# A change to a kernel

A Trainium2 kernel in raw Bass. Each change is traced through the code before it is run; then its result is given, and at the end why.

## The inputs

From the reference program:

~~~python
kernel_name = 'mk_gnn_preln_d4_gnn_r16_704b61'
~~~

The reference program's inputs, by name, type and shape:

~~~text
x: float32 [512, 512]
src: int32 [16384]
dst: int32 [16384]
edge_type_2: int32 [16384]
edge_weight: float32 [16384]
node_vec1: float32 [512, 1]
L0_gnn_W_gcn: float32 [2, 512, 512]
L0_gnn_b_gcn: float32 [2, 512]
L0_gnn_W_mlp: float32 [2, 512, 512]
L0_gnn_b_mlp: float32 [2, 512]
L1_gnn_f_w1: float32 [64, 16]
L1_gnn_f_b1: float32 [16]
L1_gnn_f_w2: float32 [16, 16]
L1_gnn_f_b2: float32 [16]
L1_gnn_s1_w: float32 [4, 16, 512]
L1_gnn_s1_b: float32 [4, 512]
L1_gnn_b1_w: float32 [4, 16, 512]
L1_gnn_b1_b: float32 [4, 512]
L1_gnn_wq: float32 [4, 512, 512]
L1_gnn_bq: float32 [4, 512]
L1_gnn_wk: float32 [4, 512, 512]
L1_gnn_bk: float32 [4, 512]
L1_gnn_wv: float32 [4, 512, 512]
L1_gnn_bv: float32 [4, 512]
L1_gnn_wo: float32 [4, 512, 512]
L1_gnn_bo: float32 [4, 512]
L1_gnn_s2_w: float32 [4, 16, 512]
L1_gnn_s2_b: float32 [4, 512]
L1_gnn_b2_w: float32 [4, 16, 512]
L1_gnn_b2_b: float32 [4, 512]
L1_gnn_m_w1: float32 [4, 512, 512]
L1_gnn_m_b1: float32 [4, 512]
L1_gnn_m_w2: float32 [4, 512, 512]
L1_gnn_m_b2: float32 [4, 512]
L2_gnn_W: float32 [512, 512]
L2_gnn_b: float32 [512]
L2_gnn_diffusion_weights: float32 [4]
L3_gnn_basis1: float32 [30, 512, 512]
L3_gnn_att1: float32 [2, 30]
L3_gnn_gate_w1: float32 [2, 512, 1]
L3_gnn_root1: float32 [512, 512]
L3_gnn_bias1: float32 [512]
L3_gnn_basis2: float32 [30, 512, 512]
L3_gnn_att2: float32 [2, 30]
L3_gnn_gate_w2: float32 [2, 512, 1]
L3_gnn_root2: float32 [512, 512]
L3_gnn_bias2: float32 [512]
~~~

## The kernel

This version passes the check below. Parts that the changes do not touch are left out, as marked.

~~~python
from contextlib import ExitStack
import concourse.bass as bass
from concourse import mybir
ALU = mybir.AluOpType
ACT = mybir.ActivationFunctionType
AX = mybir.AxisListType
F32 = mybir.dt.float32
F32R = mybir.dt.float32r
I32 = mybir.dt.int32
I16 = mybir.dt.int16
U8 = mybir.dt.uint8
P = 128
NODES = 512
D = 512
NT = NODES // P
# ... lines 16 to 23 left out
DH = D // HEADS
# ... lines 25 to 28 left out
BASES = 30
BSLOTS = 3
# ... lines 31 to 40 left out
STEPS = 3
RING = 7
EPS = 1e-5
SCALE = DH ** -0.5
# ... lines 45 to 47 left out
class Tiles:
    def __init__(self, names, base, banks=None):
        self.at = {n: j for j, n in enumerate(names)}
        self.base, self.n, self.banks = base, len(names), banks
        self.end = base + len(names)
    def bank(self, name):
        return self.banks[name] if self.banks else self.at[name] % RING
def l1_order():
# ... lines 56 to 68 left out
    o += [("M", m) for m in range(KT)] + [("X", t) for t in range(NT)]
    return o
def program(nc, x_d, src_d, dst_d, type_d, w_d, noise_d, l0, l1, l2, l3, out_d, mix_d, ct_d, x_s):
    top = ExitStack()
    with top:
        def sb(name, shape, dt=F32, ctx=top):
            return ctx.enter_context(nc.sbuf_tensor(name, shape, dt))
        def sem(name):
            return top.enter_context(nc.semaphore(name))
# ... lines 78 to 80 left out
        cnt = Tiles([("C", j) for j in range(NT)], n0.end)
        order1 = l1_order()
        n1 = Tiles(order1, cnt.end)
        assert n1.n % RING == 0
        PER = n1.n
        n2 = Tiles([("T", t) for t in range(4)] + [("A", k, t) for k in range(STEPS + 1) for t in range(4)],
# ... lines 87 to 92 left out
        hi0, e = highs([n for n in n0.at if n[0] != "H" or n[1] == 0], 0)
# ... lines 94 to 97 left out
        hi2, e = highs([n for n in n2.at if n[0] == "T" or n[1] < STEPS], HI1 + BLOCKS * PERH)
        hi3, e = highs([n for n in n3.at if n[0] in ("T", "Z") or (n[0] == "R" and n[1] == 0)], e)
        x = sb("x", [P, NT, D])
        mask = sb("mask", [P, NT, NODES])
        adj = sb("adj", [P, NT, NODES], U8)
        ident = sb("ident", [P, P])
# ... lines 104 to 113 left out
        rinv = sb("rinv", [P, NT])
# ... lines 115 to 122 left out
        dw = sb("dw", [P, STEPS + 1])
        rdw = sb("rdw", [P, STEPS, NT])
# ... lines 125 to 129 left out
        att = sb("att", [P, 2, 2 * BASES])
# ... lines 131 to 135 left out
        bas1 = sb("bas1", [P, BSLOTS, D])
# ... lines 137 to 147 left out
        Csum = sb("Csum", [P, NT, NODES], ctx=ec)
# ... lines 149 to 187 left out
        xn0 = mask
        slope, hv = mask[:, 0:2, :], mask[:, 2:4, :]
        dg = sb("dg", [P, 4, NT], ctx=ec)
        diag = sb("diag", [P, NT, P], ctx=ec)
        bas = sb("bas", [P, BSLOTS, D], ctx=ec)
        macc = sb("macc", [P, 2, D], ctx=ec)
        ec.close()
        c1 = ExitStack()
        xl = sb("xl", [P, NT, D], ctx=c1)
        yp = sb("yp", [P, NT, D], ctx=c1)
        probs_of = [yp, x]
        yT_h = sb("yT_h", [P, KT, NODES], F32R, ctx=c1)
        yT_l = sb("yT_l", [P, KT, NODES], F32R, ctx=c1)
        vm_h = sb("vm_h", [P, NT, D], F32R, ctx=c1)
        vm_l = sb("vm_l", [P, NT, D], F32R, ctx=c1)
        qk_h = sb("qk_h", [P, 2, NODES], F32R, ctx=c1)
        qk_l = sb("qk_l", [P, 2, NODES], F32R, ctx=c1)
        PT_h = sb("PT_h", [P, NT, NODES], F32R, ctx=c1)
        PT_l = sb("PT_l", [P, NT, NODES], F32R, ctx=c1)
        oT_h = sb("oT_h", [P, HEADS, NODES], F32R, ctx=c1)
        oT_l = sb("oT_l", [P, HEADS, NODES], F32R, ctx=c1)
        c1.close()
        cc = ExitStack()
        Cskip = sb("Cskip", [P, 3 * NT, NODES], ctx=cc)
        ctmp = [sb(f"ctmp{i}", [P, NODES], ctx=cc) for i in range(4)]
        rowsum = sb("rowsum", [P, 2, NT], ctx=cc)
        cc.close()
        cg.close()
        c2 = ExitStack()
        y2 = sb("y2", [P, NT, D], ctx=c2)
        y2T_h = sb("y2T_h", [P, KT, NODES], F32R, ctx=c2)
        y2T_l = sb("y2T_l", [P, KT, NODES], F32R, ctx=c2)
        adj_r = sb("adj_r", [P, NT, NODES], F32R, ctx=c2)
        cur_h = sb("cur_h", [P, 2, NT, D], F32R, ctx=c2)
        cur_l = sb("cur_l", [P, 2, NT, D], F32R, ctx=c2)
        acc2 = sb("acc2", [P, NT, D], ctx=c2)
        c2.close()
        c3 = ExitStack()
        Z_h = sb("Z_h", [P, 2, NT, D], F32R, ctx=c3)
        Z_l = sb("Z_l", [P, 2, NT, D], F32R, ctx=c3)
        C_h = sb("C_h", [P, 2, NT, NODES], F32R, ctx=c3)
        C_l = sb("C_l", [P, 2, NT, NODES], F32R, ctx=c3)
        hT_h = [sb("hT_h0", [P, KT, NODES], F32R, ctx=c3)]
# ... lines 231 to 249 left out
        tile_taken = sem("tile_taken")
# ... lines 251 to 259 left out
        pass_act = sem("pass_act")
        pass_dve = sem("pass_dve")
        ct_stored = sem("ct_stored")
        ct_loaded = sem("ct_loaded")
        basis_loaded = [sem(f"basis_loaded{s}") for s in range(BSLOTS)]
        basis_used = sem("basis_used")
        mix_stored = sem("mix_stored")
        quad_loaded = [sem(f"quad_loaded{s}") for s in range(2)]
        quad_used = sem("quad_used")
        set_taken = sem("set_taken")
        set_stored = sem("set_stored")
        emb_step = sem("emb_step")
        emb_act = sem("emb_act")
        deg_step = sem("deg_step")
        deg_act = sem("deg_act")
        deg_pool = sem("deg_pool")
        cnt_step = sem("cnt_step")
        cnt_act = sem("cnt_act")
        weight_loaded = [sem(f"weight_loaded{s}") for s in range(2)]
        weight_hi = sem("weight_hi")
        weight_lo = sem("weight_lo")
        ln_stats = sem("ln_stats")
        ln_mv = sem("ln_mv")
        ln_var = sem("ln_var")
        ln_rstd = sem("ln_rstd")
        ln_xn = sem("ln_xn")
        h0_hi = sem("h0_hi")
        h0_ready = sem("h0_ready")
        slope_ready = sem("slope_ready")
        leaky_ready = sem("leaky_ready")
        xl_ready = sem("xl_ready")
        cond_clear = sem("cond_clear")
        cond_loaded = sem("cond_loaded")
        cond_hi = sem("cond_hi")
        cond_ready = sem("cond_ready")
        braw_loaded = sem("braw_loaded")
# ... lines 296 to 301 left out
        l2_step = sem("l2_step")
# ... lines 303 to 314 left out
        def last_use(w):
            if w < W1:
                return n0.base + n0.at[(("U", "H")[w % 2], w // 2, 3)]
            if w < W2:
                i, j = divmod(w - W1, 6)
                return n1.base + i * PER + n1.at[(("v", "q", "k", "o", "M", "X")[j], 3)]
            if w == W2:
                return n2.base + n2.at[("A", 0, 3)]
            l, j = divmod(w - W3, 3)
            return n3.base + n3.at[("Z", l, j, 3) if j < 2 else ("R", l, 3)]
# ... lines 325 to 338 left out
        def _(sp):
# ... lines 340 to 348 left out
            for l in range(2):
                small(att[:, l, :], l3["att"][l].rearrange("(a r) b -> a (r b)", a=1).broadcast_to([P, 2 * BASES]))
                for i in range(QUADS):
                    c = SHIFTS - 1 + i * SHIFTS
                    small(att_shift[i * BASES:(i + 1) * BASES, l, c:c + SET_ROWS + 1:SET_ROWS], l3["att"][l].rearrange("r b -> b r"))
# ... lines 354 to 366 left out
            small(dw[:], l2["dw"].rearrange("(a d) -> a d", a=1).broadcast_to([P, STEPS + 1]))
# ... lines 368 to 385 left out
            def load_unit(t, q, s):
# ... lines 387 to 389 left out
                for i in range(QUADS):
                    src = l3["basis"][layer(t)][:, bass.ds(first + (q * (2 * PAIR) + (s * PAIR + i * apart)), PAIR), :]
                    sp.dma_start(quad[i * BASES:(i + 1) * BASES, s, :, :], src).then_inc(quad_loaded[s], 16)
# ... lines 393 to 399 left out
                        part, (first, apart) = (r * QUADS + i) * SHIFTS, first_row(t)
                        sp.dma_start(mix_d[layer(t), r, bass.ds(first + i * apart, SHIFTS), :], mixed[part:part + SHIFTS, :]
                                     ).then_inc(set_stored, 16)
            def bases(c, g):
                l, k = PIECES[c]
                for s in range(BSLOTS):
                    sp.wait_ge(basis_used, g * BSLOTS + (c * BASES + (s + 1)))
                    src = l3["basis"][l][bass.ds(g * BSLOTS + s, 1), k * P:(k + 1) * P, :]
                    sp.dma_start((bas, bas, bas1)[c][:, s, :], src.rearrange("a k n -> (a k) n")).then_inc(basis_loaded[s], 16)
            def store_mix(c):
                l, k = PIECES[c]
                sp.wait_ge(basis_used, c * BASES + (BASES + BSLOTS))
                sp.dma_start(mix_d[l, :, k * P:(k + 1) * P, :].rearrange("r p n -> p r n"), (macc, macc, macc1)[c][:]
                             ).then_inc(mix_stored, 16)
            GROUPS = BASES // BSLOTS
            groups = [(c, g) for c in range(2) for g in range(GROUPS)]
            def next_groups(count):
                for c, g in groups[:count]:
                    bases(c, g)
                    if g == GROUPS - 1:
                        store_mix(c)
                del groups[:count]
            pairs = [(t, q) for t in range(1, EARLY_SETS) for q in range(UNITS // 2)]
            def next_pair():
                load_pair(*pairs.pop(0))
            load_pair(0, 0)
            load_pair(0, 1)
            next_groups(1)
            load_pair(0, 2)
            load_pair(0, 3)
            next_groups(1)
            next_pair()
            store_set(0)
            next_pair()
            next_groups(1)
            next_pair()
            next_pair()
            next_groups(1)
            load_cond(0, 1, 1)
            next_pair()
            sp.wait_ge(pass_act, 2 * NT)
            sp.wait_ge(pass_dve, NT)
            for r in range(2):
                sp.dma_start(ct_d[r], CT[r][:]).then_inc(ct_stored, 16)
            store_set(1)
            for count in GROUPS_MID:
                next_groups(count)
                next_pair()
            for k, count in enumerate(GROUPS_0):
                next_groups(count)
                if k == 2:
                    store_set(2)
                next_pair()
            def load_biases(i):
                for j, name in enumerate(("bv", "bq", "bk", "bo", "m_b1", "m_b2")):
                    sp.dma_start(braw[2 * j:2 * j + 2, :], l1[name][bass.ds(i, 1)].broadcast_to([2, D])
                                 ).then_inc(braw_loaded, 16)
            def block_loads(i, nxt, last):
                t = i + EARLY_SETS
                load_cond(nxt, 0, i * 2 + 2)
                load_pair(t, 1)
                if not last:
                    sp.wait_ge(brow_ready, i + 1)
                    load_biases(nxt)
                load_pair(t, 2)
                load_cond(nxt, 1, i * 2 + 3)
                load_pair(t, 3)
                if last:
                    sp.wait_ge(tile_taken, n1.base + i * PER + n1.at[("PT", HEADS - 1, NT - 1)] + 1)
                    sp.dma_start(x[:], rows(x_s)).then_inc(x_loaded, 16)
                if not last:
                    load_pair(t + 1, 0)
                store_set(t)
            load_biases(0)
            sp.wait_ge(tile_taken, n0.end)
            sp.dma_start(rows(x_s), x[:]).then_inc(x_stored, 16)
            store_set(3)
            while pairs:
                next_groups(1)
                next_pair()
            next_groups(len(groups))
            load_pair(EARLY_SETS, 0)
            store_set(EARLY_SETS - 1)
            with sp.Fori(0, BLOCKS - 1) as i:
                block_loads(i, i + 1, False)
            block_loads(BLOCKS - 1, BLOCKS - 1, True)
            sp.wait_ge(tile_taken, n2.base)
            for q in range(UNITS // 2):
                load_pair(SETS - 1, q)
            for r in range(2):
                sp.dma_start(Cr[r][:], ct_d[r]).then_inc(ct_loaded, 16)
            store_set(SETS - 1)
            sp.wait_ge(set_stored, 16 * 2 * QUADS * SETS)
            with sp.Fori(0, GROUPS) as k:
                bases(2, k)
            store_mix(2)
            for t in range(NT):
                sp.wait_ge(tile_taken, n3.base + n3.at[("R", 1, t)] + 1)
                sp.dma_start(out_d[t * P:(t + 1) * P, :], x[:, t, :]).then_inc(out_stored, 16)
            sp.wait_ge(out_stored, 16 * NT)
        @block.gpsimd
        def _(pool):
            g = nc.gpsimd
            for clear in (att_shift, bias_raw, fw2, cb, craw, braw, ones, half, zero_l, minus_low, minus_loww, ident, quarter):
# ... lines 504 to 520 left out
            g.affine_select(out=ident[:], in_=ident[:], compare_op=ALU.not_equal, fill=1.0, base=0,
# ... lines 522 to 529 left out
                   ).then_inc(const_step, 1)
            pool.wait_ge(const_step, 5)
            g.iota(freq[FREQS:2 * FREQS, :], [[0, 1]], base=1, channel_multiplier=1, allow_small_or_imprecise_dtypes=True
                   ).then_inc(const_ready, 1)
            def low_weight(w, s, r):
                pool.wait_ge(weight_hi, w + 1)
                g.tensor_tensor(wl[s][:], wraw[r][:], wh[s][:].bitcast(F32), ALU.subtract).then_inc(weight_lo, 1)
            def inverse_root(n, t):
                pool.wait_ge(ln_var, n + 1)
                g.tensor_tensor(rstd[:, t:t + 1], ve[:, t:t + 1], half[:, 0:1], ALU.pow).then_inc(ln_rstd, 1)
            for w in range(2):
                low_weight(w, slot(w), w % 2)
            for t in range(NT):
                inverse_root(t, t)
            pool.wait_ge(deg_step, 1)
            g.tensor_tensor(dg[:, 2, :], dg[:, 1, :], half[:], ALU.pow).then_inc(deg_pool, 1)
            for w in range(2, W1 + 2):
                low_weight(w, slot(w), w % 2)
            for t in range(NT):
                inverse_root(NT + t, t)
            for t in range(NT):
                inverse_root(2 * NT + t, t)
            def block_lows(i, last):
                for j in (2, 3, 4):
                    low_weight(i * 6 + (W1 + j), j % 3, j % 2)
                for t in range(NT):
                    inverse_root(i * 8 + (12 + t), t)
                for j in (5, 6):
                    low_weight(i * 6 + (W1 + j), j % 3, j % 2)
                for t in range(NT):
                    inverse_root(i * 8 + (16 + t), t)
                if not last:
                    low_weight(i * 6 + (W1 + 7), 7 % 3, 7 % 2)
            with pool.Fori(0, BLOCKS - 1) as i:
                block_lows(i, False)
            block_lows(BLOCKS - 1, True)
# ... lines 566 to 574 left out
        def _(act):
            a = nc.scalar
            def high_weight(w, s, r, half_w, freed, following):
# ... lines 578 to 584 left out
                a.activation(wh[s][:], wraw[r][:], ACT.Copy).then_inc(weight_hi, 1)
# ... lines 586 to 595 left out
            def take_set(t):
# ... lines 597 to 599 left out
                a.activation(mixed[:], mix_ps[:], ACT.Copy).then_inc(set_taken, 1)
            def bank(T, name):
                return ring[:, T.bank(name), :]
            def high(T, base, name, out, func=ACT.Copy, **kw):
                act.wait_ge(tile_ready, base + (T.at[name] + 1))
# ... lines 605 to 609 left out
            act.wait_ge(tile_ready, pre.base + pre.at["tab"] + 1)
            a.activation(whiT[:], ring[:, pre.bank("tab"), 3 * P:4 * P], ACT.Copy).then_inc(whi_ready, 1)
# ... lines 612 to 614 left out
            def turn(m, q, bits):
                with act.If(((bits >> q) & 1) > 0):
                    for u in range(BODY):
# ... lines 618 to 620 left out
                        for r in range(1, scaled_by_act(u)):
                            last = a.activation(ohd[:, s, r, :], ohd[:, s, 0, :].bitcast(F32), ACT.Copy,
# ... lines 623 to 626 left out
            for m in range(NT):
# ... lines 628 to 635 left out
                a.activation(CT[1][:, m, :], edge_ps[m][2], ACT.Copy).then_inc(pass_act, 1)
                a.activation(Araw[:, m, :], edge_ps[m][0], ACT.Copy).then_inc(pass_act, 1)
# ... lines 638 to 640 left out
                if m == 1:
                    act.wait_ge(tile_taken, pre.base + pre.at["z1"] + 1)
# ... lines 643 to 648 left out
            for m in range(NT):
                act.wait_ge(deg_step, 7 + m)
                a.activation(An_h[:, m, :], Araw[:, m, :], ACT.Copy).then_inc(deg_act, 1)
            for l in range(2):
# ... lines 653 to 655 left out
                hw((2, 4)[l])
                if l == 0:
                    take_set(2)
                for m in range(KT):
                    high(n0, n0.base, ("U", l, m), u_[:, m, :])
                hw((3, 5)[l])
                if l == 1:
                    take_set(3)
                for t in range(NT):
                    act.wait_ge(tile_ready, n0.base + n0.at[("H", l, t)] + 1)
                    if t >= 2 or l:
                        act.wait_ge(leaky_ready, 4 * l + t - 1)
                    a.activation(slope[:, t % 2, :], bank(n0, ("H", l, t)), ACT.Copy, scale=0.01).then_inc(slope_ready, 1)
                    if l == 0:
                        act.wait_ge(leaky_ready, t + 1)
                        a.activation(hb_h[1][:, t, :], hv[:, t % 2, :], ACT.Copy).then_inc(hi_ready, 1)
            for j in range(NT):
                act.wait_ge(cnt_step, CNT * j + 2)
                a.activation(ctmp[3][:], ctmp[1][:], ACT.Ln).then_inc(cnt_act, 1)
            take_set(EARLY_SETS - 1)
            act.wait_ge(mix_stored, 16 * 2)
            def block_highs(i, last):
                b = i * PER + n1.base
                def hi(name, out, func=ACT.Copy):
                    high(n1, b, name, out, func)
                def hwi(j, freed):
                    if last:
                        hw(W1 + 6 * i + j)
                    else:
                        high_weight(i * 6 + (W1 + j), j % 3, j % 2, i * 3 + (W1 // 2 + j // 2), freed,
                                    block_weight(i + (j + 1) // 6, (j + 1) % 6))
                def after(name):
                    return b + (n1.at[name] + 1)
                def exps(h):
                    pr = probs_of[h % 2]
                    for j in range(NT):
                        act.wait_ge(tile_taken, after(("s", h, j)))
                        a.activation(pr[:, j, :], pr[:, j, :], ACT.Exp, bias=nmin[:, h % 2, j:j + 1], scale=-1.0,
                                     accum_out=rsum[:, h % 2, j:j + 1]).then_inc(exp_ready, 1)
# ... lines 695 to 710 left out
                def scale_probs(h):
                    act.wait_ge(rden_ready, i * (2 * HEADS) + (2 * h + 2))
                    pr = probs_of[h % 2]
                    for j in range(NT):
                        a.activation(pr[:, j, :], pr[:, j, :], ACT.Copy, scale=rden[:, h % 2, j:j + 1]).then_inc(probs_ready, 1)
# ... lines 716 to 759 left out
            for k in range(1, STEPS):
                hw(W3 + k - 1)
                for t in range(NT):
                    high(n2, n2.base, ("A", k, t), cur_h[:, k % 2, t, :], ACT.Identity, scale=rinv[:, t:t + 1])
# ... lines 764 to 767 left out
            for r in range(2):
                a.activation(C_h[:, r, :, :], Cr[r][:], ACT.Copy).then_inc(c_hi, 1)
            for t in range(NT):
                high(n3, n3.base, ("T", t), hT_h[0][:, :, t * P:(t + 1) * P])
            for l in range(2):
                act.wait_ge(tile_ready, n3.base + n3.at[("g", l)] + 1)
# ... lines 774 to 788 left out
        def _(dve):
# ... lines 790 to 794 left out
            def ready(T, base, name):
                dve.wait_ge(tile_ready, base + (T.at[name] + 1))
            def taken(T, base, name):
                dve.wait_ge(tile_taken, base + (T.at[name] + 1))
            def low(T, base, name, hi_count, out, hi, func=None, scalar=None):
# ... lines 800 to 803 left out
                if func is None:
                    v.tensor_tensor(out, src, f(hi), ALU.subtract).then_inc(tile_taken, 1)
                else:
                    v.scalar_tensor_tensor(out, src, scalar, f(hi), func, ALU.subtract).then_inc(tile_taken, 1)
# ... lines 808 to 811 left out
            def norm_stats(src, t, n):
# ... lines 813 to 817 left out
                v.tensor_scalar(ve[:, t:t + 1], mv[:, t, 1:2], EPS, None, ALU.add).then_inc(ln_var, 1)
            def normalise(out, src, t, n):
                dve.wait_ge(ln_rstd, n + 1)
                v.tensor_scalar(out, src, mv[:, t, 0:1], rstd[:, t:t + 1], ALU.subtract, ALU.mult).then_inc(ln_xn, 1)
# ... lines 822 to 830 left out
            v.scalar_tensor_tensor(turn_of[:, 2, :], turn_of[:, 0, :], BODY - 1.0, turn_of[:, 1, :], ALU.is_le, ALU.mult
                                   ).then_inc(table_ready, 1)
            dve.wait_ge(table_ready, 5)
            v.reduce_max(tile_hit[:], hit[:], AX.X).then_inc(table_ready, 1)
            dve.wait_ge(table_ready, 6)
            v.tensor_tensor(turn_hit[:], tile_hit[:].unsqueeze(2).broadcast_to([P, NT, TURNS]),
                            turn_of[:, 2, :].unsqueeze(1).broadcast_to([P, NT, TURNS]), ALU.mult).then_inc(table_ready, 1)
# ... lines 838 to 842 left out
            v.tensor_tensor(wloT[:], tab[:, 3 * P:4 * P], f(whiT[:]), ALU.subtract).then_inc(tile_taken, 1)
            ready(pre, pre.base, "flag")
            v.scalar_tensor_tensor(turn_hit[:].rearrange("p m q -> p (m q)"), bank(pre, "flag")[:, 0:NT * TURNS], 1.0,
                                   pow2[:].rearrange("p m q -> p (m q)"), ALU.min, ALU.mult).then_inc(tile_taken, 1)
            taken(pre, pre.base, "flag")
            v.reduce_sum(bits_f[:], turn_hit[:], AX.X).then_inc(table_ready, 1)
            dve.wait_ge(table_ready, 9)
            v.tensor_copy(turn_bits[:], bits_f[:]).then_inc(flags_ready, 1)
            def selectors_and_angles():
                v.tensor_scalar(selv[:, 1, :, :], selv[:, 0, :, :], 0.0, None, ALU.is_ge).then_inc(sel_step, 1)
                dve.wait_ge(sel_step, 1)
                v.scalar_tensor_tensor(sel[:].rearrange("p a b -> p (a b)"), selv[:, 0, :, :].rearrange("p a b -> p (a b)"), 1.0,
                                       selv[:, 1, :, :].rearrange("p a b -> p (a b)"), ALU.is_le, ALU.mult).then_inc(sel_step, 1)
                v.tensor_scalar(rowno[:], rowno[:], 1, None, ALU.bitwise_and).then_inc(sel_step, 1)
                dve.wait_ge(sel_step, 3)
                v.tensor_scalar(minus_odd[:], rowno[:], -1.0, None, ALU.mult).then_inc(sel_step, 1)
# ... lines 859 to 862 left out
                v.scalar_tensor_tensor(bias_rows[:], f(bias_rows[:]), minus_odd[:], bias_raw[:], ALU.mult, ALU.add).then_inc(sel_step, 1)
                v.tensor_tensor(gwl[:], gw[:], f(gwh[:]), ALU.subtract).then_inc(sel_step, 1)
                v.tensor_scalar(noise[:], noise[:], freq[:], 1.0 / PERIOD, ALU.mult, ALU.mult).then_inc(emb_step, 1)
                dve.wait_ge(emb_step, 1)
                v.tensor_scalar(noise[:], noise[:], quarter[:], None, ALU.add).then_inc(emb_step, 1)
                dve.wait_ge(emb_step, 2)
                v.tensor_scalar(rnd[:], noise[:], MAGIC, MAGIC, ALU.add, ALU.subtract).then_inc(emb_step, 1)
                dve.wait_ge(emb_step, 3)
                v.tensor_tensor(noise[:], noise[:], rnd[:], ALU.subtract).then_inc(emb_step, 1)
            def silu_argument():
                ready(pre, pre.base, "z1")
                v.tensor_scalar(sil[1][:], bank(pre, "z1")[0:COND, :], fb1[:], None, ALU.add).then_inc(tile_taken, 1)
            def silu():
                dve.wait_ge(emb_act, 2)
                v.tensor_scalar(sil[0][:], sil[0][:], 1.0, None, ALU.add).then_inc(emb_step, 1)
                dve.wait_ge(emb_step, 5)
                v.reciprocal(sil[0][:], sil[0][:]).then_inc(emb_step, 1)
                dve.wait_ge(emb_step, 6)
                v.tensor_tensor(sil[0][:], sil[0][:], sil[1][:], ALU.mult).then_inc(emb_step, 1)
            def stack_conditioning():
                xn_c = selv[:, 0, 0:NT, :].rearrange("p a b -> p (a b)")
                ready(pre, pre.base, "z2")
                v.tensor_scalar(xn_c, bank(pre, "z2"), cb[:], None, ALU.add).then_inc(tile_taken, 1)
                taken(pre, pre.base, "z2")
                v.tensor_copy(stk[:], xn_c).then_inc(emb_step, 1)
                dve.wait_ge(emb_step, 8)
                v.scalar_tensor_tensor(stk[:], f(stk[:]), minus_low[:], xn_c, ALU.mult, ALU.add).then_inc(emb_step, 1)
            def split_cond(n, count):
                dve.wait_ge(cond_loaded, count * 128 + 128)
                v.tensor_copy(cond[:, 2 * n:2 * n + 2, :], craw[:]).then_inc(cond_hi, 1)
                dve.wait_ge(cond_hi, count + 1)
                v.scalar_tensor_tensor(cond[:, 2 * n:2 * n + 2, :], f(cond[:, 2 * n:2 * n + 2, :]), minus_loww[:], craw[:],
                                       ALU.mult, ALU.add).then_inc(cond_ready, 1)
            v.engine_nop().then_inc(basis_used, BSLOTS)
            def mix_at(c, g, s):
                n = c * BASES + g * BSLOTS + s
                dve.wait_ge(basis_loaded[s], c * (16 * BASES // BSLOTS) + (g * 16 + 16))
                dve.wait_ge(basis_used, n + BSLOTS)
                pieces, sums = ((bas, macc), (bas, macc), (bas1, macc1))[c]
                for r in range(2):
                    k = r * BASES + g * BSLOTS + s
                    coef = att[:, PIECES[c][0], k:k + 1]
                    if g == s == 0:
                        if c and r == 0:
                            dve.wait_ge(mix_stored, 16 * c)
                        last = v.tensor_scalar(sums[:, r, :], pieces[:, s, :], coef, None, ALU.mult)
                    else:
                        last = v.scalar_tensor_tensor(sums[:, r, :], pieces[:, s, :], coef, sums[:, r, :], ALU.mult, ALU.add)
                last.then_inc(basis_used, 1)
            matrices = [(c, g, s) for c in range(len(PIECES)) for g in range(BASES // BSLOTS) for s in range(BSLOTS)]
            def mix(count):
                for c, g, s in matrices[:count]:
                    mix_at(c, g, s)
                del matrices[:count]
            def turn(m, q, bits):
                with dve.If(((bits >> q) & 1) > 0):
                    for u in range(BODY):
# ... lines 920 to 924 left out
                        for r in range(scaled_by_act(u), 4):
                            v.tensor_scalar(ohd[:, s, r, :], cols, dstT[:, e], scales[r][:, e], ALU.is_equal, ALU.mult)
# ... lines 927 to 931 left out
            dve.wait_ge(tile_taken, pre.base + 1)
# ... lines 933 to 940 left out
            for m in range(NT):
# ... lines 942 to 948 left out
                mix(BSLOTS)
                dve.wait_ge(pass_ready, m + 1)
                v.tensor_copy(Csum[:, m, :], edge_ps[m][1])
# ... lines 952 to 958 left out
            mix(MIX_MID[0])
            ready(mid, mid.base, "deg")
            v.tensor_copy(dg[:, 0, :], bank(mid, "deg")[:, 0:2 * NT:2]).then_inc(tile_taken, 1)
            taken(mid, mid.base, "deg")
# ... lines 963 to 967 left out
            mix(MIX_MID[1])
            dve.wait_ge(deg_pool, 1)
            v.scalar_tensor_tensor(dg[:, 3, :], dg[:, 0, :], 0.0, dg[:, 2, :], ALU.is_gt, ALU.mult).then_inc(deg_step, 1)
            dve.wait_ge(deg_step, 2)
            for j in range(NT):
                v.tensor_scalar(diag[:, j, :], ident[:], dg[:, 3, j:j + 1], None, ALU.mult).then_inc(deg_step, 1)
            mix(MIX_MID[2])
            ready(mid, mid.base, "dinv")
            v.tensor_copy(D2[:], bank(mid, "dinv")).then_inc(tile_taken, 1)
            taken(mid, mid.base, "dinv")
            dve.wait_ge(pass_act, 2 * NT)
            for m in range(NT):
                v.scalar_tensor_tensor(Araw[:, m, :], Araw[:, m, :], dg[:, 3, m:m + 1], D2[:], ALU.mult, ALU.mult).then_inc(deg_step, 1)
# ... lines 981 to 983 left out
            for l in range(2):
                gb, ub = 1 - l, l
                for m in range(KT):
                    low(n0, n0.base, ("G", l, m), hi0[("G", l, m)], hb_l[gb][:, m, :], hb_h[gb][:, m, :])
                    mix(MIX_G[m])
                for m in range(KT):
                    low(n0, n0.base, ("U", l, m), hi0[("U", l, m)], hb_l[ub][:, m, :], hb_h[ub][:, m, :])
                    mix(MIX_G[m])
                for t in range(NT):
# ... lines 993 to 995 left out
                    if l == 0:
                        dve.wait_ge(hi_ready, hi0[("H", 0, t)] + 1)
                        v.tensor_tensor(hb_l[1][:, t, :], hv[:, t % 2, :], f(hb_h[1][:, t, :]), ALU.subtract).then_inc(tile_taken, 1)
                    else:
                        v.tensor_tensor(x[:, t, :], x[:, t, :], hv[:, t % 2, :], ALU.add).then_inc(tile_taken, 1)
                    mix(MIX_H[t])
            step = [0]
            def counted(ins):
                step[0] += 1
                ins.then_inc(cnt_step, 1)
                return step[0]
            for j in range(NT):
                ready(cnt, cnt.base, ("C", j))
                if j:
                    dve.wait_ge(cnt_step, CNT * j)
                C = bank(cnt, ("C", j))
                counted(v.tensor_scalar(ctmp[0][:], C, 0.0, NOEDGE, ALU.is_equal, ALU.mult))
                counted(v.tensor_scalar(ctmp[1][:], C, 1.0, None, ALU.max))
                top_c = counted(v.reduce_max(rowsum[:, 1, j:j + 1], C, AX.X))
                v.tensor_tensor(ctmp[2][:], C, Csum[:, j, :], ALU.add).then_inc(tile_taken, 1)
                dve.wait_ge(cnt_step, top_c)
                counted(v.tensor_scalar(hasedge[:, j:j + 1], rowsum[:, 1, j:j + 1], 1.0, None, ALU.min))
                taken(cnt, cnt.base, ("C", j))
                one = counted(v.tensor_scalar(ctmp[2][:], ctmp[2][:], 1.0, None, ALU.min))
                dve.wait_ge(cnt_step, one)
                d = ctmp[2][:, j * P:(j + 1) * P]
                loop = counted(v.tensor_tensor(d, d, ident[:], ALU.add))
                dve.wait_ge(cnt_step, loop)
                total = counted(v.reduce_sum(rowsum[:, 0, j:j + 1], ctmp[2][:], AX.X))
                counted(v.tensor_copy(adj[:, j, :], ctmp[2][:]))
                dve.wait_ge(cnt_step, total)
                counted(v.reciprocal(rinv[:, j:j + 1], rowsum[:, 0, j:j + 1]))
                mix(MIX_CNT[j])
                dve.wait_ge(cnt_act, j + 1)
                counted(v.scalar_tensor_tensor(mask[:, j, :], ctmp[3][:], 1.0 / SCALE, ctmp[0][:], ALU.mult, ALU.add))
                assert step[0] == CNT * (j + 1)
            mix(len(matrices) - BASES)
            dve.wait_ge(cnt_step, CNT * NT)
            for k in range(STEPS):
                v.tensor_scalar(rdw[:, k, :], rinv[:], dw[:, k + 1:k + 2], None, ALU.mult).then_inc(l2_step, 1)
            for t in range(NT):
                norm_stats(x[:, t, :], t, NT + t)
            for t in range(NT):
                normalise(xl[:, t, :], x[:, t, :], t, NT + t)
                dve.wait_ge(ln_xn, NT + t + 1)
                v.tensor_scalar(xl[:, t, :], xl[:, t, :], 0.0, None, ALU.max).then_inc(xl_ready, 1)
            dve.wait_ge(xl_ready, NT)
            dve.wait_ge(ct_stored, 32)
            for t in range(NT):
                norm_stats(xl[:, t, :], t, 2 * NT + t)
            with dve.Fori(0, BLOCKS) as i:
                b = i * PER + n1.base
                hb = i * PERH + HI1
                def lo(name, out, hi, **kw):
                    low(n1, b, name, hb + hi1[name], out, hi, **kw)
                def stats_of(n, name, t):
                    taken(n1, b, (name, t))
                    norm_stats(xl[:, t, :], t, n)
                def conditioned(s, t):
                    n = i * 8 + (8 + 4 * "ab".index(s) + t)
                    dve.wait_ge(ln_mv, n + 1)
                    ready(n1, b, ("S" + s, t))
                    v.scalar_tensor_tensor(yp[:, t, :], xl[:, t, :], mv[:, t, 0:1], bank(n1, ("S" + s, t)), ALU.subtract,
                                           ALU.mult).then_inc(tile_taken, 1)
                    dve.wait_ge(ln_rstd, n + 1)
                    taken(n1, b, ("S" + s, t))
                    ready(n1, b, ("B" + s, t))
                    v.scalar_tensor_tensor(yp[:, t, :], yp[:, t, :], rstd[:, t:t + 1], bank(n1, ("B" + s, t)), ALU.mult,
                                           ALU.add).then_inc(tile_taken, 1)
# ... lines 1065 to 1069 left out
                def residual(name, t):
                    ready(n1, b, (name, t))
                    v.tensor_tensor(xl[:, t, :], xl[:, t, :], bank(n1, (name, t)), ALU.add).then_inc(tile_taken, 1)
                def masked(h):
                    if h == 1:
                        dve.wait_ge(x_stored, 16)
                    for j in range(NT):
                        ready(n1, b, ("s", h, j))
                        hold()
                        v.tensor_tensor_reduce(out=probs_of[h % 2][:, j, :], in0=bank(n1, ("s", h, j)), in1=mask[:, j, :],
                                               scale=-SCALE, scalar=3e38, op0=ALU.add, op1=ALU.min,
                                               accum_out=nmin[:, h % 2, j:j + 1]).then_inc(tile_taken, 1)
                def inverse_sums(h):
                    n = i * (2 * HEADS) + (2 * h + 1)
                    dve.wait_ge(exp_ready, i * 16 + (4 * h + 4))
                    v.reciprocal(rden[:, h % 2, :], rsum[:, h % 2, :]).then_inc(rden_ready, 1)
                    dve.wait_ge(rden_ready, n)
                    v.tensor_tensor(rden[:, h % 2, :], rden[:, h % 2, :], hasedge[:], ALU.mult).then_inc(rden_ready, 1)
# ... lines 1088 to 1102 left out
                v.scalar_tensor_tensor(brow[:], f(brow[:]), minus_odd[:], braw[:], ALU.mult, ALU.add).then_inc(brow_ready, 1)
# ... lines 1104 to 1148 left out
                for t in range(NT):
                    residual("X", t)
                    stats_of(i * 8 + (16 + t), "X", t)
            dve.wait_ge(tile_taken, n2.base)
            dve.wait_ge(x_loaded, 32)
            for t in range(NT):
                v.tensor_tensor(x[:, t, :], x[:, t, :], xl[:, t, :], ALU.add).then_inc(l2_step, 1)
            dve.wait_ge(ln_rstd, 44)
            for t in range(NT):
                dve.wait_ge(l2_step, STEPS + t + 1)
# ... lines 1159 to 1163 left out
            v.tensor_copy(adj_r[:], adj[:]).then_inc(l2_step, 1)
# ... lines 1165 to 1167 left out
            base = STEPS + NT + 1
            for t in range(NT):
                dve.wait_ge(hi_ready, hi2[("A", 0, t)] + 1)
                v.tensor_scalar(acc2[:, t, :], bank(n2, ("A", 0, t)), dw[:, 0:1], None, ALU.mult).then_inc(l2_step, 1)
                low(n2, n2.base, ("A", 0, t), hi2[("A", 0, t)], cur_l[:, 0, t, :], cur_h[:, 0, t, :])
            for k in range(1, STEPS + 1):
                for t in range(NT):
                    name = ("A", k, t)
                    if k < STEPS:
# ... lines 1177 to 1179 left out
                    dve.wait_ge(l2_step, base + 4 * (k - 1) + t + 1)
                    ins = v.scalar_tensor_tensor(acc2[:, t, :], bank(n2, name), rdw[:, k - 1, t:t + 1], acc2[:, t, :], ALU.mult, ALU.add)
                    if k < STEPS:
                        ins.then_inc(l2_step, 1)
                        low(n2, n2.base, name, hi2[name], cur_l[:, k % 2, t, :], cur_h[:, k % 2, t, :], func=ALU.mult,
                            scalar=rinv[:, t:t + 1])
                    else:
                        ins.then_inc(tile_taken, 1)
            for t in range(NT):
                taken(n2, n2.base, ("A", STEPS, t))
                v.scalar_tensor_tensor(x[:, t, :], acc2[:, t, :], 0.0, x[:, t, :], ALU.max, ALU.add).then_inc(l2_step, 1)
            base += 4 * STEPS
            for t in range(NT):
                dve.wait_ge(l2_step, base + t + 1)
# ... lines 1194 to 1205 left out
            for l in range(2):
                dve.wait_ge(gate_exp, l + 1)
                v.tensor_scalar(gate[:], ge[:], 1.0, None, ALU.add).then_inc(tile_taken, 1)
                taken(n3, n3.base, ("g", l))
                v.reciprocal(gate[:], gate[:]).then_inc(gate_step, 1)
                dve.wait_ge(gate_step, l + 1)
                for r in range(2):
                    for t in range(NT):
                        name = ("Z", l, r, t)
                        low(n3, n3.base, name, hi3[name], Z_l[:, r, t, :], Z_h[:, r, t, :], func=ALU.mult,
# ... lines 1216 to 1218 left out
                for t in range(NT):
# ... lines 1220 to 1222 left out
                    else:
                        ready(n3, n3.base, name)
                        v.tensor_tensor(x[:, t, :], x[:, t, :], bank(n3, name), ALU.add).then_inc(tile_taken, 1)
        @block.tensor
        def _(pe):
            te = nc.tensor
            def begin(T, base, name):
                j = T.at[name]
                if j >= RING or not isinstance(base, int):
                    pe.wait_ge(tile_taken, base + (j - RING + 1))
                elif j == 0:
                    pe.wait_ge(tile_taken, base)
                return ring[:, T.bank(name), :]
            def taken(T, base, name):
                pe.wait_ge(tile_taken, base + (T.at[name] + 1))
# ... lines 1238 to 1249 left out
            def transposes(out, ins):
                for n, ap in enumerate(ins):
                    last = te.transpose(out[:, n * P:(n + 1) * P], ap, ident[:])
                return last
            def mix_product(t, j):
# ... lines 1255 to 1260 left out
                ins = te.matmul(mix_ps[:], att_shift[0:QUADS * BASES, layer, SHIFTS - 1 - j:SHIFTS - 1 - j + P],
                                quad[0:QUADS * BASES, u % 2, j % PAIR, :], start=j == 0, stop=j == SHIFTS - 1)
# ... lines 1263 to 1266 left out
            def mix_products(which, count):
                for t, j in which[:count]:
                    mix_product(t, j)
                del which[:count]
# ... lines 1271 to 1296 left out
            for m in range(NT):
                if m:
                    mix_products(early, 8)
                if m == 1:
                    pe.wait_ge(tile_taken, pre.base + pre.at["flag"] + 1)
# ... lines 1302 to 1318 left out
                if m == 1:
                    pe.wait_ge(emb_act, 1)
                    pe.wait_ge(tile_taken, pre.base + 1)
# ... lines 1322 to 1342 left out
            for l in range(2):
                B = n0.base
                hh, hl, gh, gl, uh, ul = hb_h[l], hb_l[l], hb_h[1 - l], hb_l[1 - l], hb_h[l], hb_l[l]
                if l:
                    mix_products(early, 4)
                    taken(n0, B, ("H", 0, NT - 1))
# ... lines 1349 to 1355 left out
                taken(n0, B, ("G", l, KT - 1))
# ... lines 1357 to 1364 left out
                taken(n0, B, ("U", l, KT - 1))
# ... lines 1366 to 1371 left out
            for j in range(NT):
                out = begin(cnt, cnt.base, ("C", j))
                transposes(out, [cols(Csum, m, j) for m in range(NT)]).then_inc(tile_ready, 1)
            mix_products(early, len(early))
            pe.wait_ge(tile_taken, n1.base)
            pe.wait_ge(emb_step, 9)
            with pe.Fori(0, BLOCKS) as i:
# ... lines 1379 to 1382 left out
                def done(name):
                    taken(n1, b, name)
# ... lines 1385 to 1449 left out
                def mix_in_block(count):
                    for j in block_products[:count]:
                        mix_product(i + EARLY_SETS, j)
                    del block_products[:count]
# ... lines 1454 to 1519 left out
                for t in range(NT):
                    out = begin(n1, b, ("X", t))
# ... lines 1522 to 1535 left out
            for t in range(NT):
                taken(n2, B, ("T", t))
                multiply(begin(n2, B, ("A", 0, t)), [bias_to_rows(4, bias_rows)] + [p for k in range(KT) for p in
                         three(cols(y2T_h, k, t), cols(y2T_l, k, t), wh[s][:, k, :], wl[s][:, k, :])]).then_inc(tile_ready, 1)
            pe.wait_ge(l2_step, STEPS + NT + 1)
            for k in range(1, STEPS + 1):
                c = (k - 1) % 2
                mix_products(late, 4)
                taken(n2, B, ("A", k - 1, NT - 1))
# ... lines 1545 to 1552 left out
            for l in range(2):
                h, hl = hT_h[l], hT_l[l]
                taken(n3, B, ("T", NT - 1) if l == 0 else ("R", 0, KT - 1))
# ... lines 1556 to 1566 left out
                w = W3 + 3 * l + 2
                pe.wait_ge(weight_lo, w + 1)
                wrh, wrl = wh[slot(w)], wl[slot(w)]
                pe.wait_ge(c_ready, 2)
                taken(n3, B, ("Z", l, 1, NT - 1))
                for m in range(NT):
                    if l == 0:
                        pairs = [bias_to_columns(5, bias_rows, m)]
                        pairs += [p for k in range(KT) for p in three(cols(wrh, k, m), cols(wrl, k, m), h[:, k, :], hl[:, k, :])]
                        pairs += [p for r in range(2) for t in range(NT) for p in
                                  three(Z_h[:, r, t, m * P:(m + 1) * P], Z_l[:, r, t, m * P:(m + 1) * P], C_h[:, r, t, :], C_l[:, r, t, :])]
                    else:
                        pairs = [bias_to_rows(6, bias_rows)]
                        pairs += [p for k in range(KT) for p in three(cols(h, k, m), cols(hl, k, m), wrh[:, k, :], wrl[:, k, :])]
                        pairs += [p for r in range(2) for t in range(NT) for p in
                                  three(C_h[:, r, t, m * P:(m + 1) * P], C_l[:, r, t, m * P:(m + 1) * P], Z_h[:, r, t, :], Z_l[:, r, t, :])]
                    multiply(begin(n3, B, ("R", l, m)), pairs).then_inc(tile_ready, 1)
# ... lines 1584 to 1592 stand in the diff
_L0 = ["W_gcn", "b_gcn", "W_mlp", "b_mlp"]
_L1 = ["f_w1", "f_b1", "f_w2", "f_b2", "s1_w", "s1_b", "b1_w", "b1_b", "wq", "bq", "wk", "bk", "wv", "bv", "wo", "bo",
       "s2_w", "s2_b", "b2_w", "b2_b", "m_w1", "m_b1", "m_w2", "m_b2"]
_L2 = ["W", "b", "diffusion_weights"]
_L3 = [f"{n}{l}" for l in (1, 2) for n in ("basis", "att", "gate_w", "root", "bias")]
_INS = (["x", "src", "dst", "edge_type_2", "edge_weight", "node_vec1"] + [f"L0_gnn_{n}" for n in _L0]
        + [f"L1_gnn_{n}" for n in _L1] + [f"L2_gnn_{n}" for n in _L2] + [f"L3_gnn_{n}" for n in _L3])
def kernel(**inputs):
    import numpy as _np
    import concourse.bacc as _bacc
    from concourse import mybir as _mybir
    from concourse.bass_utils import run_bass_kernel_spmd as _run
    nc = _bacc.Bacc("TRN2", target_bir_lowering=False, num_devices=1)
    arrays, d = {}, {}
    for name in _INS:
        a = _np.ascontiguousarray(inputs[name])
        arrays[f"in_{name}"] = a
        d[name] = nc.dram_tensor(f"in_{name}", a.shape, _mybir.dt.from_np(a.dtype), kind="ExternalInput").ap()
# ... lines 1611 to 1616 left out
    l2 = {"W": d["L2_gnn_W"], "b": d["L2_gnn_b"], "dw": d["L2_gnn_diffusion_weights"]}
# ... lines 1618 to 1621 left out
~~~

## The check

Each version is built for the chip and then run in the instruction-level simulator with its race detector on. The run must end, and the outputs must be finite and agree with the reference within bounds. A version can fail by a data race, a semaphore race, a deadlock, NaN or inf, wrong values, a read of memory that it has not written, or a refusal by the build. The simulator fills memory that was never written with NaN and refuses most reads of bytes that still belong to an earlier tile.

## Change 1, to the kernel above

~~~diff
--- before.py
+++ after.py
@@ -1584,9 +1584,9 @@
 SMALL = 2 + 2 * QUADS + 4 + 7 + 1 + 2 + 6 + 1
 CNT = 10
 MIX_MID = (3, 3, 0)
-MIX_G = (2, 2, 1, 2)
-MIX_H = (1, 1, 0, 2)
-MIX_CNT = (1, 1, 1, 1)
+MIX_G = (2, 2, 2, 2)
+MIX_H = (1, 1, 1, 2)
+MIX_CNT = (0, 0, 0, 0)
 MIX_3 = (6, 2, 2)
 GROUPS_MID = (1, 1)
 GROUPS_0 = (2, 2, 2, 1, 2, 3)
~~~

### Trace

1. The hunk, line by line.
 - `MIX_G = (2, 2, 1, 2)` becomes `(2, 2, 2, 2)`. It is used by `mix(MIX_G[m])` in the vector engine's G and U loops, so it is read twice per l.
 - `MIX_H = (1, 1, 0, 2)` becomes `(1, 1, 1, 2)`. It is used in the H loop, once per l.
 - `MIX_CNT` becomes all 0. It is used once per j in the count loop.
 - Touched: the pacing of `basis_loaded[s]` and `basis_used`, the buffers `bas`, `macc`, `bas1`, and indirectly `mix_stored`. There is no new buffer, operand, bank or shape.

2. Do the counts still sum correctly? `matrices` has len(PIECES)*30 entries. The tuples `(bas, bas, bas1)[c]`, together with `bases(2, k)`, give three pieces, so 90.
 - The printed calls before l=0 are `mix(BSLOTS)` four times = 12 and `MIX_MID` 3+3+0 = 6, in all 18.
 - Old: each l gives 7+7+4 = 18, so 54 after both l. The count loop adds 4, making 58, and `mix(len(matrices) - BASES)` takes 2, making 60.
 - New: each l gives 8+8+5 = 21, so 60 after both l. The count loop adds 0 and the closing call is `mix(0)`, an empty slice.
 - Piece 2 is left untouched at 30 in both versions. The totals agree, so no matrix is lost or repeated.

3. Are the buffers still protected? `mix_at` waits `basis_loaded[s]` and `basis_used`, and at the first matrix of c=1 and of c=2 it waits `mix_stored`. The loader waits `basis_used` before it refills a slot. These values depend on c, g, s and not on the call site, so no race arises from moving a call. What moves is where the vector queue may block.

4. Which loads can the SP queue issue, and after which waits? In order:
 - Four `next_groups(1)` before the `pass_act` wait: 4 groups.
 - `GROUPS_MID = (1, 1)`: 6 groups.
 - `GROUPS_0 = (2, 2, 2, 1, 2, 3)` sums to 12: 18 groups.
 - Then `load_biases(0)` and `sp.wait_ge(tile_taken, n0.end)`.
 - Only after that, `while pairs: next_groups(1)` and `next_groups(len(groups))` issue the last 2 of the 20 groups.
 So 18*3 = 54 matrices are loadable before the SP queue passes the `n0.end` wait. The old schedule had used exactly 54 by the end of the n0 phase.

5. First trip, l=0, new values. The running count is 18, then 26 after G, 34 after U, and 35, 36, 37, 39 over H. Matrix index 36 (c=1, g=2) is now wanted after H(0,2). Its load follows `store_set(2)` and `load_pair` for later pairs. Those depend on tensor-queue products whose placement is partly left out, so this point is not decided here.

6. Last trip, l=1. The count starts at 39.
 - G: 41, 43, 45, 47.
 - U: 49, 51, 53, 55.
 After `low` of U(1,3), `mix(2)` runs indices 53 and 54. Index 53 is c=1, g=7, s=2, the last matrix of group 18, and its load is issued before the `n0.end` wait. Index 54 is c=1, g=8, s=0.
 The wait is `basis_loaded[0] >= 1*(16*30//3) + 8*16 + 16 = 304`. Eighteen groups give at most 18*16 = 288.

7. Can the 19th group arrive meanwhile? The SP queue stands at `sp.wait_ge(tile_taken, n0.end)`. That count needs all n0 tiles, including H(1,0) to H(1,3). Their increments are `v.tensor_tensor(x[:, t, :], ... ).then_inc(tile_taken, 1)`, issued on the vector queue after the U loop. The Trainium skill states that the VectorE queue is strict FIFO, so those takes cannot pass the blocked matrix. The vector queue waits for the SP queue and the SP queue waits for the vector queue.

8. Would the old values have met this? Old count before the last H takes: 36+7+7 = 50, then 51, 52, 52. The final `mix(2)` reaches 54 after H(1,3) has been taken. Index 54 was reached only in the count loop, after `n0.end`. The cycle therefore comes from the new numbers. Extra unseen `mix` calls in the left-out lines could only raise the count further.

9. Weighing. The edit keeps the total and the slot guards, so values and races look sound. The cycle in steps 6 and 7 does not depend on timing: 304 against at most 288. The left-out order around step 5 could only block sooner, with the same kind of failure. The forecast is a hang, with the vector queue stopped at the first matrix of group 8 of piece 1.

Verdict before the run: it deadlocks (chance of passing: 3 in 100).

### Result

The version deadlocked.

~~~text
DeadlockException: Deadlock detected!
simulate(): machine quiescent with 49 timeline(s) still parked — deadlock:
  core 0 I-1103: parked on SemWait { wait: SyncWait { sync_type: semaphore, id: 145, ant_name: Some("ln_var"), wait_mode: sem_ge_imm, wait_value: Some(5), wait_reg: None }, receive_overhead_ns: 35 }
  core 0 I-2002: parked on SemWait { wait: SyncWait { sync_type: semaphore, id: 151, ant_name: Some("leaky_ready"), wait_mode: sem_ge_imm, wait_value: Some(5), wait_reg: None }, receive_overhead_ns: 8 }
  core 0 I-3744: parked on SemWait { wait: SyncWait { sync_type: semaphore, id: 122, ant_name: Some("basis_loaded0"), wait_mode: sem_ge_imm, wait_value: Some(304), wait_reg: None }, receive_overhead_ns: 11 }
[cut]
~~~

## Trying a fix

Steps 6 and 7 found it: `basis_loaded0` at 304 is the load of matrix 54, which the new `MIX_G` and `MIX_H` request before the last H takes. The 19th and 20th groups must be issued before the SP queue's `n0.end` wait; this keeps all three changed tuples.

~~~diff
--- before.py
+++ after.py
@@ -472,4 +472,5 @@
                 store_set(t)
             load_biases(0)
+            next_groups(len(groups))
             sp.wait_ge(tile_taken, n0.end)
             sp.dma_start(rows(x_s), x[:]).then_inc(x_stored, 16)
~~~

All 20 groups now precede `n0.end`, so `basis_loaded[0]` can reach 304 and then 320. The added `store_mix(1)` waits for `basis_used` 63, which the vector queue supplies with `mix(2)` after H(1,3), without needing `x_stored`. The later `next_groups` calls get an empty list. Every pair load keeps its place before the new line. The remaining risk is a left-out wait in the H phase on a later SP action, or a buffer overlap, but the old schedule makes both unlikely. Chance of passing: 88 in 100.

The patched version passed the check.

The pass confirms that loading all 20 groups ahead of the `n0.end` wait cures the fault with the three tuples kept; the patched version was not run on a chip. The store of `x` now also waits for `basis_used` 63. "Every pair load keeps its place before the new line" is false: `load_pair(EARLY_SETS, 0)` follows it. "Unlikely" rested on left-out lines. A larger `GROUPS_0` is another place for these loads.

## Why change 1 failed

On an in-order queue a consumer may ask only for loads that its feeder issues before waiting for that consumer's later work. The strict FIFO order of VectorE, which step 7 takes from the Trainium skill, makes this binding. Before the change, the count-loop mixes came after every n0 take and so protected these lines. The waits are in the program itself, so a chip would hang too.

The trace in hindsight. The forecast was right, by the true cause. Steps 4, 6 and 7 decided it.

One slip: step 1 lists "`bas1`" among the touched buffers. The altered calls hand out only matrices 18 to 59, and `bas1` belongs to c=2, matrices 60 to 89, as step 2 itself implies.

Step 5 left matrix 36 open because of left-out lines; the first result settles that it was passed, since the vector queue reached matrix 54. Step 3's claim of no race was not run to the end in the failing version. The patched version, with the same tuples, ran to the end with the race detector on and reported none.

To carry over. When work is moved earlier on one in-order queue, recount at each call site the highest item it asks for against the loads the feeding queue issues before its first wait that needs the consumer's work after that call site; equal totals do not close this.
